# A change to a kernel

A Trainium2 kernel in raw Bass for eight cores. Each change is traced through the code before it is run; then its result is given, and at the end why.

## The inputs

From the reference program:

~~~python
kernel_name = 'mk_recurrent_d1_jaxref_1024_9f5075'
def setup_inputs(seed: int = 0):
    np.random.seed(seed)
    _w = jnp.asarray
    def _L0_attn_setup():
        import jax, jax.numpy as jnp
        import numpy as np
        DECAY_MIN = 0.9
        DECAY_MAX = 0.999
        def _reference_tuple_inner(x, Wq, Wk, Wv, Wo, bo, Wg, bg, decay_param):
            B, L, D = x.shape
            M = Wq.shape[1]
            decay = DECAY_MIN + jax.nn.sigmoid(decay_param) * (DECAY_MAX - DECAY_MIN)
            q = x @ Wq
            k = x @ Wk
            v = x @ Wv
            gates = jax.nn.sigmoid(x @ Wg + bg)[..., 0]
            S0 = jnp.zeros((B, M, M), x.dtype)
            def scan_fn(S, inp):
                q_t, k_t, v_t, g_t = inp
                gk = k_t * g_t[:, None]
                gv = v_t * g_t[:, None]
                S = decay * S + gk[:, :, None] * gv[:, None, :]
                out_t = jnp.einsum('bd,bde->be', q_t, S)
                return (S, out_t)
            S_final, outs = jax.lax.scan(scan_fn, S0, (q.transpose(1, 0, 2), k.transpose(1, 0, 2), v.transpose(1, 0, 2), gates.T))
            outs = outs.transpose(1, 0, 2)
            y = outs @ Wo + bo
            return (y, S_final)
        key = jax.random.key(seed)
        ks = jax.random.split(key, 6)
        B, L, D, M = (8, 4096, 1024, 64)
        s = 0.02
        return {'x': jax.random.normal(ks[0], (B, L, D), jnp.float32), 'Wq': jax.random.normal(ks[1], (D, M), jnp.float32) * s, 'Wk': jax.random.normal(ks[2], (D, M), jnp.float32) * s, 'Wv': jax.random.normal(ks[3], (D, M), jnp.float32) * s, 'Wo': jax.random.normal(ks[4], (M, D), jnp.float32) * s, 'bo': jnp.zeros((D,), jnp.float32), 'Wg': jax.random.normal(ks[5], (D, 1), jnp.float32) * s, 'bg': jnp.zeros((1,), jnp.float32), 'decay_param': jnp.full((1,), 0.5, jnp.float32)}
    _L0_attn_in = _L0_attn_setup()
    def _L0_ffn_setup():
        import jax, jax.numpy as jnp
        import numpy as np
        DIM = 1024
        HIDDEN = 3072
        SCALE = 1.0 / 127.0
        def _dequant(w_int, dtype):
            return w_int.astype(dtype) * jnp.asarray(SCALE, dtype)
        key = jax.random.key(seed)
        k_x, k_g, k_u, k_d = jax.random.split(key, 4)
        x = jax.random.normal(k_x, (4, 2048, DIM), dtype=jnp.float32)
        w_gate = jax.random.randint(k_g, (HIDDEN, DIM), -127, 128, dtype=jnp.int32)
        w_up = jax.random.randint(k_u, (HIDDEN, DIM), -127, 128, dtype=jnp.int32)
        w_down = jax.random.randint(k_d, (DIM, HIDDEN), -127, 128, dtype=jnp.int32)
        return {'x': x, 'w_gate': w_gate, 'w_up': w_up, 'w_down': w_down}
    _L0_ffn_in = _L0_ffn_setup()
    _d = {
        "L0_attn_x": _L0_attn_in["x"],
        "L0_attn_Wq": _L0_attn_in["Wq"],
        "L0_attn_Wk": _L0_attn_in["Wk"],
        "L0_attn_Wv": _L0_attn_in["Wv"],
        "L0_attn_Wo": _L0_attn_in["Wo"],
        "L0_attn_bo": _L0_attn_in["bo"],
        "L0_attn_Wg": _L0_attn_in["Wg"],
        "L0_attn_bg": _L0_attn_in["bg"],
        "L0_attn_decay_param": _L0_attn_in["decay_param"],
        "L0_ffn_w_gate": _L0_ffn_in["w_gate"],
        "L0_ffn_w_up": _L0_ffn_in["w_up"],
        "L0_ffn_w_down": _L0_ffn_in["w_down"],
    }
    _x0 = _d["L0_attn_x"]
    _d["L0_attn_x"] = jax.random.normal(jax.random.fold_in(jax.random.key(seed), 1), (4, 4096, 1024), dtype=_x0.dtype)
    del _x0
    return _d
~~~

## The kernel

This version passes the check below. Parts that the changes do not touch are left out, as marked.

~~~python
import numpy as np
import ml_dtypes
from contextlib import ExitStack
import concourse.bass as bass
import concourse.mybir as mybir
from concourse.bass_utils import run_bass_kernel_spmd
F32 = mybir.dt.float32
F16 = mybir.dt.float16
BF16 = mybir.dt.bfloat16
I32 = mybir.dt.int32
AF = mybir.ActivationFunctionType
OP = mybir.AluOpType
D = 1024
M = 64
H = 3072
N = 2048
NH = N // 2
NCH = N // 128
HCH = NCH // 2
NDC = D // 128
NHC = H // 128
WC = 194
NXS = 4
NGU = 5
NPAIR = NHC // 2
NCST = 64 + 192 + 4 + NCH + 2
QS = float(np.float32(1.0 / 127.0))
HS = 2.0 ** -7
EPS = 1e-5
DECAY_MIN, DECAY_MAX = 0.9, 0.999
SIDE = ("tr", "cw", "kvg", "qkT", "px", "S0", "score", "recur")
PLAIN = [(0, 0), (1, 0), (0, 1), (1, 1)]
DSEQ = [(0, 1), (0, 5), (0, 2), (0, 6), (1, 1), (0, 7), (0, 3), (0, 4), (1, 5), (1, 6), (1, 2), (1, 7), (1, 3), (1, 4)]
# ... lines 34 to 36 left out
    for k, (P, m) in enumerate(DSEQ[28 * half:28 * half + 28]):
        p = P % 4
        sums = lambda *which: [("SD", (P + 1, i)) for i in which] if p < 3 else []
# ... lines 40 to 79 left out
def stage_order():
# ... lines 81 to 133 left out
    hooks = {0: [("recur", 4)], 1: [("score", 5), ("mask", 5)], 4: [("recur", 5), ("score", 6), ("mask", 6)],
             6: [("recur", 6), ("score", 7), ("mask", 7)], 8: [("recur", 7)]}
    hook = lambda k: hooks.setdefault(k, [])
    at = (7, 8, 9, 11, 12, 13, 15, 16)
    normed = [k + 2 for k in at]
# ... lines 139 to 175 left out
def build_nc():
    nc = bass.Bass("TRN2", target_bir_lowering=False)
    xpfm = nc.dram_tensor("xpfm", [8, 128, NDC * 256], F32, kind="ExternalInput").ap()
    xtm = nc.dram_tensor("xtm", [N, D], F32, kind="ExternalInput").ap()
    wall = nc.dram_tensor("wall", [128, NDC * WC], F32, kind="ExternalInput").ap()
    wob = nc.dram_tensor("wob", [M + 1, D], F32, kind="ExternalInput").ap()
    wgu = nc.dram_tensor("wgu", [NHC, 128, 2048], I32, kind="ExternalInput").ap()
    wdt = nc.dram_tensor("wdt", [NHC, 128, 1024], I32, kind="ExternalInput").ap()
    cst = nc.dram_tensor("cst", [128, NCST], F32, kind="ExternalInput").ap()
    out = nc.dram_tensor("out", [N, D], F32, kind="ExternalOutput").ap()
    order = stage_order()
    with ExitStack() as stack:
        E_ = stack.enter_context
        sb = lambda name, shape, dt: E_(nc.sbuf_tensor(name, shape, dt))
# ... lines 190 to 234 left out
        xp = [t[:].bitcast(BF16) for t in xr]
        sg = [sg_all[:, 512 * i:512 * i + 512] for i in range(3)]
        id16 = con[:, 0:64].bitcast(F16)
        idb, tril, mean_w = (con[:, 64 * i:64 * i + 64].bitcast(BF16) for i in range(1, 4))
# ... lines 239 to 241 left out
        bank = [E_(nc.psum_tensor(f"bank{i}", [128, 512], F32)) for i in range(8)]
        W_A, W_B, W_D = bank[4:6], bank[0:2], bank[2:4]
        sem = lambda name: E_(nc.semaphore(name))
# ... lines 245 to 247 left out
        ld_x = [sem(f"ld_x{i}") for i in range(8)]
        ld_xp = [sem(f"ld_xp{i}") for i in range(2)]
        ld_gate = [sem(f"ld_gate{i}") for i in range(NGU)]
        ld_up = [sem(f"ld_up{i}") for i in range(NGU)]
        ld_wd = [sem(f"ld_wd{i}") for i in range(2)]
        ld_tc = [sem(f"ld_tc{i}") for i in range(3)]
        ld_res = [sem(f"ld_res{i}") for i in range(2)]
        st_out = [sem(f"st_out{i}") for i in range(2)]
        pe_cw = sem("pe_cw")
        pe_tr = sem("pe_tr")
        pe_kvg = sem("pe_kvg")
        pe_qkT = sem("pe_qkT")
        pe_px = sem("pe_px")
        pe_S0 = sem("pe_S0")
        pe_score = sem("pe_score")
        pe_recur = sem("pe_recur")
        pe_gate = sem("pe_gate")
        pe_up = sem("pe_up")
        pe_m1 = sem("pe_m1")
        pe_m2 = sem("pe_m2")
        pe_m3 = sem("pe_m3")
        pe_m4 = sem("pe_m4")
        pe_m5 = sem("pe_m5")
        pe_m6 = sem("pe_m6")
        pe_m7 = sem("pe_m7")
        pe_wo = sem("pe_wo")
        pe_dprod = sem("pe_dprod")
        act_norm = sem("act_norm")
        act_xnT = sem("act_xnT")
        act_qkT = sem("act_qkT")
        act_pxsq = sem("act_pxsq")
        act_silu = sem("act_silu")
        act_seed = sem("act_seed")
        act_final = sem("act_final")
        act_dseed = sem("act_dseed")
        dve_const = sem("dve_const")
        dve_dcy = sem("dve_dcy")
        dve_cw = sem("dve_cw")
        dve_bst = sem("dve_bst")
        dve_mv = sem("dve_mv")
        dve_ve = sem("dve_ve")
        dve_xnT = sem("dve_xnT")
        dve_kvg = sem("dve_kvg")
        dve_zn = sem("dve_zn")
        dve_gate = sem("dve_gate")
        dve_kvs = sem("dve_kvs")
        dve_su = sem("dve_su")
        dve_px = sem("dve_px")
        dve_pstep = sem("dve_pstep")
        dve_pve = sem("dve_pve")
        dve_pzn = sem("dve_pzn")
        dve_kvp = sem("dve_kvp")
        dve_S0 = sem("dve_S0")
        dve_mask = sem("dve_mask")
        dve_state = sem("dve_state")
# ... lines 303 to 320 left out
        def x_tile(i):
            if 4 <= i < 8:
                return wd[:, (i + 4) * 2048:(i + 5) * 2048].bitcast(F32)
            return xs[i % NXS][:]
        def x_landed(i):
            return (ld_x[i], 16) if i < 8 else (ld_x[i % NXS], 16 * (i // NXS))
        def xnT_by_act(i):
            return i in (1, 6) or i >= 8
        def xnT_done(i):
            if xnT_by_act(i):
                return act_xnT, sum(xnT_by_act(j) for j in range(i + 1))
            return dve_xnT, sum(not xnT_by_act(j) for j in range(i + 1))
        def read_out(stage, i):
            if stage == "tr":
                return xnT_done(i)
            sem_of = {"cw": dve_cw, "kvg": dve_kvg, "qkT": act_qkT, "px": dve_px, "S0": dve_S0,
                      "score": dve_mask, "recur": dve_state}
            return sem_of[stage], i + 1
        side_bank, side_free, at = {}, {}, [None, None]
        for n, unit in enumerate(u for u in order if u[0] in SIDE and not (u[0] == "tr" and u[1] < 8)):
            side_bank[unit] = bank[6 + n % 2]
            if at[n % 2]:
# ... lines 343 to 346 left out
        def gu_loads(idx):
            return 16 * (idx // NGU + 1)
        def hcols(hc, n0, n):
            return slice(hc * NH + n0, hc * NH + n0 + n)
        DGROUP = ((0, 0), (1, 1), (0, 1), (1, 0))
        def dprod(P, m):
            return DSEQ.index((P, m)) + 1
        spare = [SD_home[0][:, 1536:2048], SD_home[1][:, 1536:2048], S_w[1][:, 512:1024], S_w[3][:, 512:1024]]
        def TD_home(half, i, d, n):
            if i == 1:
                return wd_cols(d, 1, n)
            if half == 0:
                if i == 2:
                    return xnT[:, d * 512:(d + n) * 512]
                if i == 3 and d >= 8:
                    return spare[d - 8]
                return gu[(4 + d // 4) % NGU if i == 3 else 1 + d // 4][:, d % 4 * 512:(d % 4 + n) * 512]
# ... lines 364 to 369 left out
        def TD_copy(i, d):
            return bass.AP(hT, 2 * d * NH + (i - 2) * 256, [[NHC * NH, 128], [NH, 2], [1, 256]])
        def TD_copied(P, i):
            return (i == 2 and P in (2, 3)) or (i in (3, 4) and P == 3)
        def wd_cols(hc, dh, n):
            if n == 1:
                return wd[:, hc * 1024 + dh * 512:hc * 1024 + dh * 512 + 512]
            return bass.AP(wd, hc * 1024 + dh * 512, [[NHC * 1024, 128], [1024, n], [1, 512]])
        def td_done(half, i):
            return ((6, 9, 12, 15), (6, 21, 24, 27))[half][i - 1]
        def sd_done(P, i):
            return 18 * (P // 4) + 4 * (P % 4) + 2 + i
        def SD_chunks(i, d, n):
            if i < 3:
                return SD_home[i - 1][:, d * 128:(d + n) * 128]
            return S_w[(2 if i == 3 else 0) + d // 8][:, d % 8 * 128:(d % 8 + n) * 128]
        def res_added(f):
            return (pool_res, f + 1) if f < 16 else (dve_res, f - 15)
        D_A, D_B, D_D = bank[4:6], bank[0], bank[2]
        D_WO = [bank[1], bank[3], bank[1], bank[3]]
        block = stack.enter_context(nc.Block())
        @block.tensor
        def _(pe):
            def gate(k):
# ... lines 394 to 402 left out
                for dc in range(NDC):
                    mm = pe.matmul(out=bank[2 * (k % 3)][:], lhsT=gu[hc % NGU][:, dc * 128:(dc + 1) * 128],
                                   rhs=xnT[:, dc * NH + nh * 512:dc * NH + nh * 512 + 512],
                                   start=(dc == 0), stop=(dc == NDC - 1))
                mm.then_inc(pe_gate, 1)
            def up(k):
                hc, nh = PLAIN[k]
                if nh == 0:
                    pe.wait_ge(ld_up[hc % NGU], gu_loads(hc))
                for dc in range(NDC):
                    mm = pe.matmul(out=bank[2 * (k % 3) + 1][:],
                                   lhsT=gu[hc % NGU][:, 1024 + dc * 128:1024 + (dc + 1) * 128],
                                   rhs=xnT[:, dc * NH + nh * 512:dc * NH + nh * 512 + 512],
                                   start=(dc == 0), stop=(dc == NDC - 1))
                mm.then_inc(pe_up, 1)
            def product(out, weight, moving, start):
                for d in range(4):
                    mm = pe.matmul(out=out[:], lhsT=weight(d), rhs=moving(d), start=(start and d == 0),
                                   stop=(d == 3), skip_group_check=True)
                return mm
            def win(k):
                g, q = k // 4, k % 4
                w, half, first = g - 1, g // NPAIR, g in (1, NPAIR)
                buf = [gu[(2 * g + i) % NGU] for i in range(2)]
                A = lambda m, r, c: lambda d: buf[r - 1][:, m * 1024 + (4 * c - 4 + d) * 128:
                                                         m * 1024 + (4 * c - 3 + d) * 128]
                B = lambda r, c: lambda d: xnT[:, (4 * r - 4 + d) * NH + (c - 1) * 512:
                                               (4 * r - 4 + d) * NH + c * 512]
                S = lambda i, m: lambda d: S_w[i - 1][:, m * 512 + d * 128:m * 512 + (d + 1) * 128]
                T = lambda i: lambda d: T_w[i - 1][:, d * 512:(d + 1) * 512]
                if q == 0:
# ... lines 434 to 436 left out
                    else:
                        pe.wait_ge(act_silu, 4 * g)
                    product(W_A[0], A(0, 1, 1), B(1, 1), True).then_inc(pe_m1, 1)
                    product(W_D[0], S(1, 0), T(1), True).then_inc(pe_m5, 1)
                    if g == NPAIR:
                        pe.wait_ge(act_final, 16)
                        pe.wait_ge(dve_sg, 16)
                    else:
                        pe.wait_ge(dve_h, 4 * g)
                    product(W_A[1], A(1, 1, 1), B(1, 1), True).then_inc(pe_m1, 1)
                    product(W_D[1], S(1, 1), T(1), True).then_inc(pe_m5, 1)
                elif q == 1:
                    pe.wait_ge(dve_S, 4 * w + 2)
                    pe.wait_ge(act_seed, 4 * w + 1)
                    product(W_A[0], S(2, 0), T(2), False).then_inc(pe_m6, 1)
                    product(W_B[0], A(0, 1, 2), B(2, 1), False).then_inc(pe_m2, 1)
                    pe.wait_ge(act_seed, 4 * w + 3)
                    product(W_A[1], S(2, 1), T(2), False).then_inc(pe_m6, 1)
                    product(W_B[1], A(1, 1, 2), B(2, 1), False).then_inc(pe_m2, 1)
                elif q == 2:
                    if first:
                        pe.wait_ge(dve_S, 4 * w + 4)
                    pe.wait_ge(dve_add, 4 * w + 1)
                    product(W_A[0], S(3, 0), T(3), False).then_inc(pe_m7, 1)
                    product(W_D[0], S(4, 0), B(2, 2), False).then_inc(pe_m3, 1)
                    pe.wait_ge(dve_add, 4 * w + 2)
                    product(W_A[1], S(3, 1), T(3), False).then_inc(pe_m7, 1)
                else:
                    if first:
                        pe.wait_ge(dve_T, 4 * half + 4)
                    pe.wait_ge(dve_add, 4 * w + 3)
                    product(W_A[0], A(0, 2, 2), T(4), False).then_inc(pe_m4, 1)
                    product(W_D[1], S(4, 1), B(2, 2), False).then_inc(pe_m3, 1)
                    pe.wait_ge(dve_add, 4 * w + 4)
                    product(W_A[1], A(1, 2, 2), T(4), False).then_inc(pe_m4, 1)
            def dproduct(out, h, w, start, d0=0, d1=12):
                for d in range(d0, d1):
                    mm = pe.matmul(out=out[:], lhsT=h(d), rhs=w(d), start=(start and d == 0),
                                   stop=(d == 11), skip_group_check=True)
                return mm
            def wo_product(P, n):
                r, dh = DGROUP[n]
                f, c = 4 * P + n, 2 * P + r
                if f == 0:
                    pe.wait_ge(ld_wo, 16)
                if f >= 2:
                    pe.wait_ge(dve_sg, f - 1)
                pe.wait_ge(dve_state, c + 1)
                pe.matmul(out=D_WO[n][:], lhsT=outsa[:, c % 8 * 128:(c % 8 + 1) * 128],
                          rhs=wo[:, dh * 512:(dh + 1) * 512], start=True, stop=True).then_inc(pe_wo, 1)
            def dp(P, m):
                half, p = P // 4, P % 4
                hblk = lambda r, c: lambda d: hT[:, hcols(12 * (c - 1) + d, (2 * p + r - 1) * 128, 128)]
                wblk = lambda r: lambda d: wd_cols(12 * (r - 1) + d, r - 1, 1)
                B21 = lambda d: wd_cols(12 + d, 0, 1)
                sums = lambda i: lambda d: SD_chunks(i, d, 1)
                tsum = lambda i: lambda d: TD_copy(i, d) if TD_copied(P, i) else TD_home(half, i, d, 1)
                A = D_A[p % 2]
                if m == 1:
                    if p == 0:
                        pe.wait_ge(act_silu, 4 * NPAIR * (half + 1))
                    elif p >= 2:
                        pe.wait_ge(act_final, 4 * P - 4)
                    if P == 0:
                        pe.wait_ge(ld_wd[0], 16 * 12)
                        pe.wait_ge(ld_wd[1], 16 * 12)
                    mm = dproduct(A, hblk(1, 1), wblk(1), True)
                elif m == 5:
                    if p == 0:
                        pe.wait_ge(dve_h, 4 * NPAIR * (half + 1))
                        pe.wait_ge(dve_TD, td_done(half, 1))
                    else:
                        pe.wait_ge(act_final, 4 * P - 1)
                    pe.wait_ge(dve_SD, sd_done(P, 1))
                    mm = dproduct(D_D, sums(1), tsum(1), True)
                elif m == 6:
                    pe.wait_ge(act_dseed, 2 * P + 1)
                    if p == 0:
                        pe.wait_ge(dve_TD, td_done(half, 2))
                    elif P == 2:
                        pe.wait_ge(ld_tc[0], 16)
                    pe.wait_ge(dve_SD, sd_done(P, 2))
                    mm = dproduct(A, sums(2), tsum(2), False)
                elif m == 2:
                    pe.wait_ge(act_dseed, 2 * P + 1)
                    mm = dproduct(D_B, hblk(1, 2), B21, False)
                elif m == 7:
                    pe.wait_ge(dve_dadd, 2 * P + 1)
                    if p == 0:
                        pe.wait_ge(dve_TD, td_done(half, 3))
                    elif P == 3:
                        pe.wait_ge(ld_tc[1], 16 * 6)
                    pe.wait_ge(dve_SD, sd_done(P, 3))
                    mm = dproduct(A, sums(3), tsum(3), False)
                elif m == 3:
                    pe.wait_ge(dve_SD, sd_done(P, 4))
                    mm = dproduct(D_D, sums(4), wblk(2), False)
                else:
                    pe.wait_ge(dve_dadd, 2 * P + 2)
                    if p == 0:
                        pe.wait_ge(dve_TD, td_done(half, 4))
                    elif P == 3:
                        pe.wait_ge(ld_tc[2], 16 * 3)
                    dproduct(A, hblk(2, 2), tsum(4), False, 0, 6)
                    wo_product(P, 3)
                    mm = dproduct(A, hblk(2, 2), tsum(4), False, 6, 12)
                mm.then_inc(pe_dprod, 1)
            pe.wait_ge(ld_const, 16)
            for stage, i in order:
                ps = side_bank.get((stage, i))
                if (stage, i) in side_free:
                    pe.wait_ge(*side_free[stage, i])
                if stage == "warm":
                    for n in range(i):
                        pe.matmul(out=bank[7][:, 0:384], lhsT=idb, rhs=kbf, start=True, stop=True)
                elif stage == "tr":
                    if 4 <= i < 8:
                        pe.wait_ge(*xnT_done(i - 2))
                    pe.wait_ge(act_norm, i + 1)
                    for dc in range(NDC):
                        mm = pe.transpose(out=ps.bitcast(F16)[:, dc * 128:(dc + 1) * 128],
                                          in_=xnt[i % 2][:, dc * 128:(dc + 1) * 128],
                                          identity=id16)
                    mm.then_inc(pe_tr, 1)
                elif stage == "cw":
                    for dc in range(NDC):
                        mm = pe.matmul(out=ps[:, 0:129], lhsT=mean_w,
                                       rhs=wa[:, dc * WC:dc * WC + 129],
                                       start=(dc == 0), stop=(dc == NDC - 1))
                    mm.then_inc(pe_cw, 1)
                elif stage == "kvg":
                    if i == 0:
                        pe.wait_ge(ld_wa, 16)
                    pe.wait_ge(*xnT_done(i))
                    for dc in range(NDC):
                        c0 = dc * NH + (i % 8) * 128
                        mm = pe.matmul(out=ps[:, 0:WC], lhsT=xnT[:, c0:c0 + 128],
                                       rhs=wa[:, dc * WC:(dc + 1) * WC],
                                       start=(dc == 0), stop=(dc == NDC - 1))
                    mm.then_inc(pe_kvg, 1)
                elif stage == "qkT":
                    c = i % 8
# ... lines 579 to 583 left out
                elif stage == "px":
# ... lines 585 to 592 left out
                    for dc in range(NDC):
                        mm = pe.matmul(out=ps[:, 130:131], lhsT=xpsq[i % 2][:, dc * 128:(dc + 1) * 128],
                                       rhs=wa[:, 129:130],
                                       start=(dc == 0), stop=(dc == NDC - 1))
                    mm.then_inc(pe_px, 1)
                elif stage == "S0":
                    pe.wait_ge(dve_kvp, 2)
                    for cc in range(NCH):
                        mm = pe.matmul(out=ps[:, 0:M], lhsT=kvp[:, cc * 128:(cc + 1) * 128],
                                       rhs=kvp[:, cc * 128 + 64:(cc + 1) * 128],
                                       start=(cc == 0), stop=(cc == NCH - 1))
                    mm.then_inc(pe_S0, 1)
                elif stage == "score":
                    c = i % 8
# ... lines 607 to 609 left out
                    pe.matmul(out=ps[:, 0:128], lhsT=qkT[:, c * 256 + 128:(c + 1) * 256],
                              rhs=qkT[:, c * 256:c * 256 + 128],
                              start=True, stop=True).then_inc(pe_score, 1)
                elif stage == "recur":
                    c = i % 8
# ... lines 615 to 621 left out
                    pe.matmul(out=ps[:, 0:128], lhsT=kvs[:, c * 128 + 64:(c + 1) * 128 + 64], rhs=pt[i % 2][:],
                              start=True, stop=False)
                    pe.matmul(out=ps[:, 0:128], lhsT=S_bf[i % 2][:],
                              rhs=qkT[:, c * 256:c * 256 + 128], start=False, stop=True)
                    pe.matmul(out=ps[:, 128:192], lhsT=kvs[:, c * 128:(c + 1) * 128],
                              rhs=kvs[:, c * 128 + 64:(c + 1) * 128],
                              start=True, stop=True).then_inc(pe_recur, 1)
                elif stage == "gate":
                    gate(i)
# ... lines 631 to 636 left out
                elif stage == "wo":
                    wo_product(*i)
        @block.vector
        def _(v):
            def B_blk(r, c):
                return bass.AP(xnT, (4 * r - 4) * NH + (c - 1) * 512, [[NDC * NH, 128], [NH, 4], [1, 512]])
            def A_blk(g, r, c):
                return bass.AP(gu[(2 * g + r - 1) % NGU], (4 * c - 4) * 128,
                               [[2048, 128], [1024, 2], [1, 512]])
            def wait_weights(g, r):
                idx = 2 * g + r - 1
                v.wait_ge(ld_gate[idx % NGU], gu_loads(idx))
                v.wait_ge(ld_up[idx % NGU], gu_loads(idx))
            def S1(g):
                wait_weights(g, 1)
                wait_weights(g, 2)
                v.tensor_tensor(out=S_w[0][:], in0=A_blk(g, 2, 1), in1=A_blk(g, 2, 2),
                                op=OP.add).then_inc(dve_S, 1)
            def S2(g):
                v.wait_ge(dve_S, 4 * (g - 1) + 1)
                v.tensor_tensor(out=S_w[1][:], in0=S_w[0][:], in1=A_blk(g, 1, 1),
                                op=OP.subtract).then_inc(dve_S, 1)
            def S3(g):
                v.tensor_tensor(out=S_w[2][:], in0=A_blk(g, 1, 1), in1=A_blk(g, 2, 1),
                                op=OP.subtract).then_inc(dve_S, 1)
            def S4(g):
                v.wait_ge(dve_S, 4 * (g - 1) + 2)
                v.tensor_tensor(out=S_w[3][:], in0=A_blk(g, 1, 2), in1=S_w[1][:],
                                op=OP.subtract).then_inc(dve_S, 1)
            def h_of(g, r, c, up, silu):
                v.scalar_tensor_tensor(out=hT[:, hcols((2 * g + r - 1) % NHC, (c - 1) * 512, 512)],
                                       in0=up, scalar=QS * HS, in1=silu, op0=OP.mult,
                                       op1=OP.mult).then_inc(dve_h, 1)
            def h_blk(P, r, c, d, n):
                return bass.AP(hT, (12 * (c - 1) + d) * NH + (2 * (P % 4) + r - 1) * 128,
                               [[NHC * NH, 128], [NH, n], [1, 128]])
            def SD_1(P, d, n):
                v.tensor_tensor(out=SD_chunks(1, d, n), in0=h_blk(P, 2, 1, d, n), in1=h_blk(P, 2, 2, d, n),
                                op=OP.add).then_inc(dve_SD, 1)
            def SD_2(P, d, n):
                v.tensor_tensor(out=SD_chunks(2, d, n), in0=SD_chunks(1, d, n), in1=h_blk(P, 1, 1, d, n),
                                op=OP.subtract).then_inc(dve_SD, 1)
            def SD_3(P):
                for d, n in ((0, 8), (8, 4)):
                    op = v.tensor_tensor(out=SD_chunks(3, d, n), in0=h_blk(P, 1, 1, d, n), in1=h_blk(P, 2, 1, d, n),
                                         op=OP.subtract)
                op.then_inc(dve_SD, 1)
            def SD_4(P):
                v.wait_ge(dve_SD, sd_done(P, 2))
                for d, n in ((0, 8), (8, 4)):
                    op = v.tensor_tensor(out=SD_chunks(4, d, n), in0=h_blk(P, 1, 2, d, n), in1=SD_chunks(2, d, n),
                                         op=OP.subtract)
                op.then_inc(dve_SD, 1)
            def SD_sum(P, i):
                if i == 1:
                    v.wait_ge(pe_dprod, dprod(P - 1, 5))
                    SD_1(P, 0, 12)
                elif i == 2:
                    v.wait_ge(pe_dprod, dprod(P - 1, 6))
                    v.wait_ge(dve_SD, sd_done(P, 1))
                    SD_2(P, 0, 12)
                elif i == 3:
                    if P % 4:
                        v.wait_ge(pe_dprod, dprod(P - 1, 7))
                    else:
                        v.wait_ge(pe_m3, 2 * (NPAIR * (P // 4 + 1) - 1))
                    SD_3(P)
                else:
                    if P % 4:
                        v.wait_ge(pe_dprod, dprod(P - 1, 3))
                    SD_4(P)
            def TD_sum(half, i, n):
# ... lines 709 to 730 left out
                        op = v.tensor_tensor(out=TD_home(half, 3, d, c), in0=TD_home(half, 2, d, c),
                                             in1=wd_cols(d, 0, c), op=OP.subtract)
                    op.then_inc(dve_TD, 1)
                else:
                    v.wait_ge(pe_m4, 2 * (NPAIR * (half + 1) - 1))
                    d, c = 4 * n, 4
                    v.tensor_tensor(out=TD_home(half, 4, d, c), in0=wd_cols(12 + d, 0, c), in1=TD_home(half, 2, d, c),
                                    op=OP.subtract).then_inc(dve_TD, 1)
            def add_C12(P):
                v.wait_ge(act_dseed, 2 * P + 2)
                v.wait_ge(pe_dprod, dprod(P, 6))
                v.tensor_tensor(out=D_D[:], in0=D_A[P % 2][:], in1=m5[P % 2][:], op=OP.add).then_inc(dve_dadd, 1)
            def add_C22(P):
                v.wait_ge(pe_dprod, dprod(P, 7))
                v.tensor_tensor(out=m5[P % 2][:], in0=D_A[P % 2][:], in1=m5[P % 2][:],
                                op=OP.add).then_inc(dve_dadd, 1)
            def dfin(P, n):
                r, dh = DGROUP[n]
                f, chunk, cols = 4 * P + n, 2 * P + r, slice(dh * 512, (dh + 1) * 512)
                if f == 31:
                    v.wait_ge(pe_wo, 32)
                    v.wait_ge(ld_res[r], 16 * 8)
                    parts = [slice(0, 256), slice(256, 512)]
                    for k, part in enumerate(parts):
                        v.wait_ge(act_final, 32 + k)
                        v.tensor_tensor(out=sg[f % 3][:, part], in0=sg[f % 3][:, part], in1=D_WO[n][:, part],
                                        op=OP.mult).then_inc(dve_sg, 1)
                    for k, part in enumerate(parts):
                        v.wait_ge(dve_sg, 32 + k)
                        v.tensor_tensor(out=xr[r][:, dh * 512:(dh + 1) * 512][:, part], in0=sg[f % 3][:, part],
                                        in1=xr[r][:, dh * 512:(dh + 1) * 512][:, part],
                                        op=OP.add).then_inc(dve_res, 1)
                    return
                v.wait_ge(act_final, f + 1)
                v.wait_ge(pe_wo, f + 1)
                v.tensor_tensor(out=sg[f % 3], in0=sg[f % 3], in1=D_WO[n][:], op=OP.mult).then_inc(dve_sg, 1)
                if P >= 4:
                    v.wait_ge(ld_res[r], 16 * (chunk // 2 + 1))
                    v.wait_ge(dve_sg, f + 1)
                    v.tensor_tensor(out=xr[r][:, cols], in0=sg[f % 3], in1=xr[r][:, cols],
                                    op=OP.add).then_inc(dve_res, 1)
            def T_sum(half, i):
                out, in0, in1 = ((T_w[0], B_blk(1, 2), B_blk(1, 1)), (T_w[1], B_blk(2, 2), T_w[0]),
                                 (T_w[2], B_blk(2, 2), B_blk(1, 2)), (T_w[3], B_blk(2, 1), T_w[1]))[i]
                if i in (1, 3):
                    v.wait_ge(dve_T, 4 * half + (1 if i == 1 else 2))
                v.tensor_tensor(out=out, in0=in0, in1=in1, op=OP.subtract).then_inc(dve_T, 1)
            v.memset(econst[:], float(np.exp(-1.0)))
            v.memset(outsa[M:M + 1, :], 1.0)
            v.memset(mhalf[:], -0.5).then_inc(dve_const, 1)
            for stage, i in order:
                ps = side_bank.get((stage, i))
                if stage == "stats":
                    v.wait_ge(*x_landed(i))
                    v.bn_stats(out=bst[i % 2][:, 0:6], in_=x_tile(i)[:, 0:512])
# ... lines 786 to 790 left out
                    v.tensor_scalar(out=ve[:, i:i + 1], in0=mv[:, 2 * i + 1:2 * i + 2], scalar1=EPS,
                                    scalar2=None, op0=OP.add).then_inc(dve_ve, 1)
                elif stage == "ev" and not xnT_by_act(i):
                    v.wait_ge(pe_tr, i + 1)
                    v.tensor_copy(out=bass.AP(xnT, (i % 8) * 128, [[NDC * NH, 128], [NH, NDC], [1, 128]]),
# ... lines 796 to 824 left out
                elif stage == "gates_1":
                    hs = slice(8 * i, 8 * i + 8)
                    v.wait_ge(pool_e, i + 1)
                    v.tensor_scalar(out=e8[2][:], in0=e8[1][:], scalar1=1.0, scalar2=None,
# ... lines 829 to 836 left out
                elif stage in ("kvs_v", "kvs_k"):
                    to_s = lambda c0: bass.AP(kvs, c0, [[HCH * 128 + 64, 128], [128, HCH], [1, 64]])
                    of_qkv = lambda c0: bass.AP(qkv, c0, [[HCH * 192, 128], [192, HCH], [1, 64]])
                    per_token = lambda t: bass.AP(t, 8 * i, [[NCH, 128], [1, HCH], [0, 64]])
                    if stage == "kvs_v":
                        v.wait_ge(dve_gate, 3 * i + 3)
# ... lines 843 to 859 left out
                elif stage == "px_gates_0":
                    sums = bass.AP(su, 0, [[2 * NCH, 128], [2, NCH]])
                    squares = bass.AP(su, 1, [[2 * NCH, 128], [2, NCH]])
                    v.wait_ge(dve_px, NCH)
                    v.tensor_scalar(out=t16[0][:], in0=sums, scalar1=1.0 / D, scalar2=None,
                                    op0=OP.mult).then_inc(dve_pstep, 1)
                    v.wait_ge(dve_pstep, 1)
# ... lines 867 to 921 left out
                elif stage == "h":
# ... lines 923 to 925 left out
                    v.scalar_tensor_tensor(out=hT[:, hcols(hc, nh * 512, 512)],
                                           in0=bank[2 * (i % 3) + 1][:], scalar=QS * HS,
                                           in1=sg[i % 2], op0=OP.mult,
                                           op1=OP.mult).then_inc(dve_h, 1)
                elif stage == "TS_0":
# ... lines 931 to 946 left out
                elif stage == "S_half":
                    if i == 0:
                        v.wait_ge(pe_dprod, dprod(3, 3))
                        S1(NPAIR)
                        S2(NPAIR)
# ... lines 952 to 954 left out
                elif stage == "win":
# ... lines 956 to 958 left out
                    if q == 1:
# ... lines 960 to 965 left out
                        v.wait_ge(pe_m2, 2 * w + 2)
                        h_of(g, 1, 1, W_B[1][:], sg[0])
                    elif q == 2:
                        for m in range(2):
# ... lines 970 to 972 left out
                    elif q == 3:
# ... lines 974 to 977 left out
                        v.wait_ge(dve_add, 4 * w + 4)
                        h_of(g, 2, 2, m5[1][:], sg[1])
                        v.wait_ge(act_silu, 4 * g + 3)
                        v.wait_ge(pe_m3, 2 * w + 2)
                        h_of(g, 1, 2, W_D[1][:], sg[2])
                        v.wait_ge(act_silu, 4 * g + 4)
                        v.wait_ge(pe_m4, 2 * w + 2)
                        h_of(g, 2, 1, W_A[1][:], sg[0])
                        if following:
                            S2(g + 1)
# ... lines 988 to 991 left out
                elif stage == "SD_early":
                    P, k = i
                    if k == 1:
                        if P == 0:
                            v.wait_ge(pe_px, NCH)
                        else:
                            v.wait_ge(pe_dprod, 28)
                        v.wait_ge(dve_h, 4 * (NPAIR * (P // 4 + 1) - 2))
                        SD_1(P, 0, 8)
                    else:
                        if P == 0:
                            v.wait_ge(pe_S0, 1)
                        v.wait_ge(dve_SD, 18 * (P // 4) + 1)
                        SD_2(P, 0, 8)
                elif stage == "SD_late":
                    P, k = i
                    if k == 1:
                        v.wait_ge(dve_h, 4 * NPAIR * (P // 4 + 1))
                        SD_1(P, 8, 4)
                    else:
                        v.wait_ge(dve_SD, 18 * (P // 4) + 3)
                        SD_2(P, 8, 4)
                elif stage == "SD":
                    SD_sum(*i)
                elif stage == "addD":
                    add_C12(i)
                elif stage == "addM":
                    add_C22(i)
                elif stage == "dfin":
                    dfin(*i)
        @block.scalar
        def _(s):
            def dsilu(P, n):
                f = 4 * P + n
                if n == 1:
                    s.wait_ge(dve_dadd, 2 * P + 2)
                else:
                    s.wait_ge(pe_dprod, dprod(P, (2, 0, 3, 4)[n]))
                if f >= 3:
                    s.wait_ge(*res_added(f - 3))
                if f == 31:
                    for part in (slice(0, 256), slice(256, 512)):
                        s.activation(out=sg[f % 3][:, part], in_=D_A[P % 2][:, part], func=AF.Silu,
                                     scale=QS / HS).then_inc(act_final, 1)
                    return
                s.activation(out=sg[f % 3], in_=(D_B, m5[P % 2], D_D, D_A[P % 2])[n][:], func=AF.Silu,
                             scale=QS / HS).then_inc(act_final, 1)
            s.dma_start(out=con[:], in_=cst).then_inc(ld_const, 16)
            s.wait_ge(dve_const, 1)
            s.activation(out=tscr[:], in_=mhalf[:], func=AF.Silu)
            for stage, i in order:
                ps = side_bank.get((stage, i))
                if stage == "norm":
                    s.wait_ge(pool_nb, i + 1)
                    if i >= 2:
                        s.wait_ge(pe_tr, i - 1)
                    s.activation(out=xnt[i % 2], in_=x_tile(i), func=AF.Identity,
                                 scale=rs[:, i:i + 1], bias=nb[:, i:i + 1]).then_inc(act_norm, 1)
                elif stage == "ev" and xnT_by_act(i):
                    s.wait_ge(pe_tr, i + 1)
                    if i == 8:
                        s.wait_ge(pe_dprod, dprod(1, 6))
                        s.wait_ge(ld_tc[0], 16)
                    s.activation(out=bass.AP(xnT, (i % 8) * 128, [[NDC * NH, 128], [NH, NDC], [1, 128]]),
                                 in_=side_bank["tr", i].bitcast(F16)[:], func=AF.Copy).then_inc(act_xnT, 1)
                elif stage == "qkT":
                    c = i % 8
                    s.wait_ge(pe_qkT, i + 1)
                    s.activation(out=qkT[0:M, c * 256:(c + 1) * 256], in_=ps.bitcast(BF16)[0:M, 0:256],
                                 func=AF.Copy).then_inc(act_qkT, 1)
                elif stage == "px_sq":
                    t = i // 2
                    if i % 2 == 0:
# ... lines 1065 to 1067 left out
                    s.activation(out=xpsq[i % 2], in_=xp[t % 2][:, i % 2 * 1024:i % 2 * 1024 + 1024],
                                 func=AF.Square).then_inc(act_pxsq, 1)
                elif stage == "plain":
                    s.wait_ge(pe_gate, i + 1)
                    if i >= 2:
                        s.wait_ge(dve_h, i - 1)
                    s.activation(out=sg[i % 2], in_=bank[2 * (i % 3)][:], func=AF.Silu,
                                 scale=QS).then_inc(act_silu, 1)
                elif stage == "win":
                    g, q = i // 4, i % 4
                    w = g - 1
                    if q == 0:
                        for m in range(2):
                            if g == NPAIR and m == 1:
                                s.wait_ge(dve_sg, 15)
                            s.wait_ge(pe_m1, 2 * w + m + 1)
                            s.activation(out=W_B[m][:], in_=W_A[m][:],
                                         func=AF.Copy).then_inc(act_seed, 1)
                            s.wait_ge(pe_m5, 2 * w + m + 1)
                            s.activation(out=m5[m][:], in_=W_D[m][:],
                                         func=AF.Copy).then_inc(act_seed, 1)
                    elif q == 1:
                        if g == NPAIR:
                            s.wait_ge(*res_added(15))
                        s.wait_ge(pe_m2, 2 * w + 1)
                        s.activation(out=sg[0], in_=W_B[0][:], func=AF.Silu,
                                     scale=QS).then_inc(act_silu, 1)
                    elif q == 2:
                        s.wait_ge(dve_add, 4 * w + 3)
                        s.activation(out=sg[1], in_=m5[0][:], func=AF.Silu,
                                     scale=QS).then_inc(act_silu, 1)
                        s.wait_ge(pe_m3, 2 * w + 1)
                        s.activation(out=sg[2], in_=W_D[0][:], func=AF.Silu,
                                     scale=QS).then_inc(act_silu, 1)
                    else:
                        s.wait_ge(pe_m4, 2 * w + 1)
                        s.activation(out=sg[0], in_=W_A[0][:], func=AF.Silu,
                                     scale=QS).then_inc(act_silu, 1)
                elif stage == "dB":
                    s.wait_ge(pe_dprod, dprod(i, 1))
                    if i > 0:
                        s.wait_ge(act_final, 4 * i - 3)
                    s.activation(out=D_B[:], in_=D_A[i % 2][:], func=AF.Copy).then_inc(act_dseed, 1)
                elif stage == "dm5":
                    s.wait_ge(pe_dprod, dprod(i, 5))
                    s.activation(out=m5[i % 2][:], in_=D_D[:], func=AF.Copy).then_inc(act_dseed, 1)
                elif stage == "dsilu":
                    dsilu(*i)
                elif stage == "x_load" and i >= 12:
                    s.wait_ge(act_norm, i - NXS + 1)
                    s.dma_start(out=x_tile(i), in_=xtm[i * 128:(i + 1) * 128, :]).then_inc(x_landed(i)[0], 16)
                elif stage == "tcopy_act":
                    s.wait_ge(pe_dprod, dprod(0, 4))
                    s.dma_start(out=bass.AP(hT, 0, [[NHC * NH, 128], [NH, 24], [1, 256]]),
                                in_=TD_home(0, 2, 0, 12)).then_inc(ld_tc[0], 16)
        @block.gpsimd
        def _(g):
            def load_gate(idx):
                g.dma_start(out=gu[idx % NGU][:, 0:1024],
                            in_=wgu[idx % NHC][:, 0:1024]).then_inc(ld_gate[idx % NGU], 16)
            def load_up(idx):
                g.dma_start(out=gu[idx % NGU][:, 1024:2048],
                            in_=wgu[idx % NHC][:, 1024:2048]).then_inc(ld_up[idx % NGU], 16)
            for stage, i in order:
# ... lines 1132 to 1190 left out
                elif stage == "gu_pre":
                    if i == 24:
                        g.wait_ge(pe_dprod, dprod(2, 7))
                        g.wait_ge(ld_tc[1], 16 * 6)
                    elif i == 26:
                        g.wait_ge(pe_dprod, dprod(2, 4))
                        g.wait_ge(ld_tc[2], 16 * 3)
                    load_gate(i)
# ... lines 1199 to 1222 left out
        def _(y):
            for stage, i in order:
# ... lines 1225 to 1250 left out
                elif stage == "tcopy":
                    y.wait_ge(pe_dprod, dprod(i, 4))
                    homes = {1: [(0, 4), (4, 4), (8, 1), (9, 1), (10, 1), (11, 1)], 2: [(0, 4), (4, 4), (8, 4)]}[i]
                    for d, n in homes:
# ... lines 1255 to 1259 left out
_CACHE = {}
def _get_nc():
    if "nc" not in _CACHE:
        nc = build_nc()
        nc.finalize()
        _CACHE["nc"] = nc
    return _CACHE["nc"]
# ... lines 1267 to 1310 left out
    for core in range(8):
# ... lines 1312 to 1334 left out
    for core in range(8):
# ... lines 1336 to 1339 left out
~~~

## The check

Each version is built for the chip and then run in the instruction-level simulator with its race detector on. The run must end, and the outputs must be finite and agree with the reference within bounds. A version can fail by a data race, a semaphore race, a deadlock, NaN or inf, wrong values, a read of memory that it has not written, or a refusal by the build. The simulator fills memory that was never written with NaN and refuses most reads of bytes that still belong to an earlier tile.

## Change 1, to the kernel above

~~~diff
--- before.py
+++ after.py
@@ -272,6 +272,8 @@
         pe_m7 = sem("pe_m7")
         pe_wo = sem("pe_wo")
         pe_dprod = sem("pe_dprod")
+        pe_last = sem("pe_last")
+        act_split = sem("act_split")
         act_norm = sem("act_norm")
         act_xnT = sem("act_xnT")
         act_qkT = sem("act_qkT")
@@ -471,7 +473,7 @@
                     product(W_A[1], A(1, 2, 2), T(4), False).then_inc(pe_m4, 1)
             def dproduct(out, h, w, start, d0=0, d1=12):
                 for d in range(d0, d1):
-                    mm = pe.matmul(out=out[:], lhsT=h(d), rhs=w(d), start=(start and d == 0),
+                    mm = pe.matmul(out=out, lhsT=h(d), rhs=w(d), start=(start and d == 0),
                                    stop=(d == 11), skip_group_check=True)
                 return mm
             def wo_product(P, n):
@@ -500,7 +502,7 @@
                     if P == 0:
                         pe.wait_ge(ld_wd[0], 16 * 12)
                         pe.wait_ge(ld_wd[1], 16 * 12)
-                    mm = dproduct(A, hblk(1, 1), wblk(1), True)
+                    mm = dproduct(A[:], hblk(1, 1), wblk(1), True)
                 elif m == 5:
                     if p == 0:
                         pe.wait_ge(dve_h, 4 * NPAIR * (half + 1))
@@ -508,7 +510,7 @@
                     else:
                         pe.wait_ge(act_final, 4 * P - 1)
                     pe.wait_ge(dve_SD, sd_done(P, 1))
-                    mm = dproduct(D_D, sums(1), tsum(1), True)
+                    mm = dproduct(D_D[:], sums(1), tsum(1), True)
                 elif m == 6:
                     pe.wait_ge(act_dseed, 2 * P + 1)
                     if p == 0:
@@ -516,10 +518,10 @@
                     elif P == 2:
                         pe.wait_ge(ld_tc[0], 16)
                     pe.wait_ge(dve_SD, sd_done(P, 2))
-                    mm = dproduct(A, sums(2), tsum(2), False)
+                    mm = dproduct(A[:], sums(2), tsum(2), False)
                 elif m == 2:
                     pe.wait_ge(act_dseed, 2 * P + 1)
-                    mm = dproduct(D_B, hblk(1, 2), B21, False)
+                    mm = dproduct(D_B[:], hblk(1, 2), B21, False)
                 elif m == 7:
                     pe.wait_ge(dve_dadd, 2 * P + 1)
                     if p == 0:
@@ -527,19 +529,29 @@
                     elif P == 3:
                         pe.wait_ge(ld_tc[1], 16 * 6)
                     pe.wait_ge(dve_SD, sd_done(P, 3))
-                    mm = dproduct(A, sums(3), tsum(3), False)
+                    mm = dproduct(A[:], sums(3), tsum(3), False)
                 elif m == 3:
                     pe.wait_ge(dve_SD, sd_done(P, 4))
-                    mm = dproduct(D_D, sums(4), wblk(2), False)
+                    mm = dproduct(D_D[:], sums(4), wblk(2), False)
                 else:
                     pe.wait_ge(dve_dadd, 2 * P + 2)
                     if p == 0:
                         pe.wait_ge(dve_TD, td_done(half, 4))
                     elif P == 3:
                         pe.wait_ge(ld_tc[2], 16 * 3)
-                    dproduct(A, hblk(2, 2), tsum(4), False, 0, 6)
-                    wo_product(P, 3)
-                    mm = dproduct(A, hblk(2, 2), tsum(4), False, 6, 12)
+                    if P == 7:
+                        for k in range(2):
+                            part = slice(256 * k, 256 * k + 256)
+                            if k == 0:
+                                pe.wait_ge(act_split, 1)
+                            mm = dproduct(D_A[1 - k][:, part], hblk(2, 2), lambda d: tsum(4)(d)[:, part], False)
+                            if k == 0:
+                                mm.then_inc(pe_last, 1)
+                                wo_product(P, 3)
+                    else:
+                        dproduct(A[:], hblk(2, 2), tsum(4), False, 0, 6)
+                        wo_product(P, 3)
+                        mm = dproduct(A[:], hblk(2, 2), tsum(4), False, 6, 12)
                 mm.then_inc(pe_dprod, 1)
             pe.wait_ge(ld_const, 16)
             for stage, i in order:
@@ -755,7 +767,6 @@
                         v.wait_ge(act_final, 32 + k)
                         v.tensor_tensor(out=sg[f % 3][:, part], in0=sg[f % 3][:, part], in1=D_WO[n][:, part],
                                         op=OP.mult).then_inc(dve_sg, 1)
-                    for k, part in enumerate(parts):
                         v.wait_ge(dve_sg, 32 + k)
                         v.tensor_tensor(out=xr[r][:, dh * 512:(dh + 1) * 512][:, part], in0=sg[f % 3][:, part],
                                         in1=xr[r][:, dh * 512:(dh + 1) * 512][:, part],
@@ -1025,15 +1036,22 @@
                 f = 4 * P + n
                 if n == 1:
                     s.wait_ge(dve_dadd, 2 * P + 2)
+                elif f == 31:
+                    s.wait_ge(pe_last, 1)
                 else:
                     s.wait_ge(pe_dprod, dprod(P, (2, 0, 3, 4)[n]))
                 if f >= 3:
                     s.wait_ge(*res_added(f - 3))
                 if f == 31:
-                    for part in (slice(0, 256), slice(256, 512)):
-                        s.activation(out=sg[f % 3][:, part], in_=D_A[P % 2][:, part], func=AF.Silu,
+                    for k, part in enumerate((slice(0, 256), slice(256, 512))):
+                        if k == 1:
+                            s.wait_ge(pe_dprod, dprod(7, 4))
+                        s.activation(out=sg[f % 3][:, part], in_=D_A[1 - k][:, part], func=AF.Silu,
                                      scale=QS / HS).then_inc(act_final, 1)
                     return
+                if f == 29:
+                    s.activation(out=D_A[0][:, 256:512], in_=D_A[1][:, 256:512],
+                                 func=AF.Copy).then_inc(act_split, 1)
                 s.activation(out=sg[f % 3], in_=(D_B, m5[P % 2], D_D, D_A[P % 2])[n][:], func=AF.Silu,
                              scale=QS / HS).then_inc(act_final, 1)
             s.dma_start(out=con[:], in_=cst).then_inc(ld_const, 16)
~~~

### Trace

1. The hunks, in order.
 - Two semaphores are added, `pe_last` and `act_split`.
 - `dproduct` passes `out=out` instead of `out=out[:]`; the callers for m = 1, 5, 6, 2, 7, 3 now pass `A[:]`, `D_D[:]` or `D_B[:]`.
 - In `dp`, m = 4, P = 7 becomes two 12-matmul column halves. k = 0 goes to `D_A[1][:, 0:256]` (bank 5), k = 1 to `D_A[0][:, 256:512]` (bank 4). `wo_product(7, 3)` sits between them, and k = 0 first waits `act_split` 1.
 - `dfin`, f = 31: one loop does multiply, wait and add per half.
 - `dsilu`: f = 31 waits `pe_last` 1, reads bank 5 for k = 0, then waits `pe_dprod` for (7,4) and reads bank 4 for k = 1. f = 29 first copies `D_A[1][:, 256:512]` into `D_A[0][:, 256:512]` and increments `act_split`.

2. The `out` argument. Every caller of `dproduct` now gives an access pattern: `A[:]`, `D_D[:]`, `D_B[:]`, or `D_A[1 - k][:, part]`. The other P of m = 4 use `A[:]` in both calls. No caller still passes a bare tensor, so these hunks leave P = 0 to 6 unchanged.

3. Shapes in the split. `lhsT` is 128 columns of `hT`, the moving operand is `tsum(4)(d)[:, part]` with 256 columns, and the output has 256 columns of one bank. `TD_copied(7, 4)` is false, since it needs P == 3, so the 3-D `TD_copy` pattern is not sliced here. `TD_home(1, 4, d, 1)` lies partly in left-out lines; its full form served as a 512-column operand. The lambda reads `part` at the call, inside the same trip, so late binding picks the right half.

4. Arithmetic. Before m = 4, bank 5 holds m1 + m6 + m7 of P = 7. The copy waits `dve_dadd` 2·7+2 = 16, given by `add_C22(7)`, which itself waits `pe_dprod` for (7,7). The copied half therefore contains all three products. k = 0 adds the fourth product to columns 0:256 in bank 5, and k = 1 adds it to columns 256:512 in bank 4. Column indices match in both, and the copy is fp32 to fp32.

5. Does `start=False` into bank 4 accumulate onto data ScalarE wrote? The Trainium skill's PSUM page says ScalarE writes neither set nor clear the written bits, and a matmul without the first flag adds only where the bit is set. Bank 4 was last cleared by m1 of P = 6, with `start=True` at d = 0 over 512 columns, which set all columns over all 128 partitions. m6, m7 and m4 of P = 6 followed without a start. The wo products go to `D_WO`, banks 1 and 3, and P = 7 uses bank 5. The bits in bank 4 are still set, so k = 1 adds. The same holds for bank 5 from m1 of P = 7. The seed survives.

6. Who else may touch bank 5 during the copy? PE's next write there is k = 0, held by `pe.wait_ge(act_split, 1)`. DVE's last read is `add_C22(7)`, finished at `dve_dadd` 16. PE's m3 of P = 7 writes bank 2. No collision on bank 5.

7. Who else may touch bank 4 during the copy? Its readers for P = 6 are `dB(6)` on ACT, `add_C12(6)` and `add_C22(6)` on DVE, and silu f = 27 on ACT. The DVE reads end before `dve_dadd` 14, below the 16 that the copy waits for. PE's m4 of P = 6 ended before f = 27 could start, by its `pe_dprod` wait.

8. Is f = 27's read of bank 4 ordered with the copy's write on the same ACT queue? The f = 29 waits are `dve_dadd` 16 and `res_added(26)`, that is `dve_res` 11; neither names `act_final` 28 directly. `dB` does carry a wait of ACT on its own `act_final` for a comparable reuse, so the question is real. The PSUM page says ScalarE is strict FIFO, and silu f = 28 lies between. A chain also exists if `dfin(6, 3)`, which waits `act_final` 28, comes before `addM` 7 on DVE. That order is in left-out lines. The visible part of `DSEQ` puts (P,4) before (P+1,5), (P+1,6) and (P+1,7), which makes it likely. This remains a small doubt.

9. PE deadlock at `act_split`? The copy comes just before silu f = 29, after the same waits: `add_C22(7)` needing (7,7), and `dve_res` 11. ACT's earlier f = 28 needs (7,2). In the old code `wo_product(7, 3)`, in the middle of m = 4, already waited `dve_sg` 30, which needs `act_final` 30, that is f = 29. So f = 29 never depended on a matmul of (7,4). `wo_product(7, 3)` still waits `dve_sg` 30 with `dfin(7, 1)` needing `pe_wo` 30, issued earlier on PE. No cycle.

10. The end on ACT. `pe_last` is incremented by the d = 11 matmul of k = 0. ACT then reads bank 5 while PE writes bank 3 and bank 4: different banks. k = 1 ends with `mm.then_inc(pe_dprod, 1)`, the last assigned `mm`, so `pe_dprod` counts once for (7,4). ACT waits that before reading bank 4. The f = 31 branch still waits `res_added(28)` before overwriting `sg[1]`.

11. The DVE loop. `dve_sg` is 31 after f = 30. k = 0: `act_final` 32, the multiply makes 32, wait 32, the add makes `dve_res` 16. k = 1: `act_final` 33, the multiply makes 33, wait 33, the add makes 17. The multiply reads bank 3, whose product is complete at `pe_wo` 32, while ACT uses banks 5 and 4. `pe_wo` 32 comes before k = 1 on PE, so DVE waits on nothing circular. The increments of `dve_res` keep their order and count.

12. Legality of the copy. ScalarE may read and write PSUM in fp32, and `dB` does the same kind of PSUM-to-PSUM copy. The later `m5[1]` read is outside the eight banks, which fill PSUM, so it adds no bank conflict. Nothing closes this as an error.

13. Weighing. The riskiest new access is the ACT write into bank 4 that PE then accumulates onto. It is closed toward PE by `pe.wait_ge(act_split, 1)`, toward DVE by `s.wait_ge(dve_dadd, 2 * P + 2)`, and in value by the bits set in P = 6. The only residue is the same-queue reuse after f = 27, which probably `dfin(6, 3)` covers. The forecast is that the version passes.

Verdict before the run: it passes the check (chance of passing: 86 in 100).

### Result

The version passed the check. It also gave the right result on a Trainium2 chip.

## Why change 1 passed

A near version failed with a data race:

~~~text
PsumBankConflict: PSUM bank conflict (core 0): Activation READ(bank5) and the earlier PE WRITE(bank5) both use PSUM bank 5, partitions 0-31, and nothing orders them: the earlier instruction is PE instruction #2734 and engine Activation is only synchronized with PE instructions through #2721.
Prior Instruction I-3396 :  PE Matmult out=[dt.float32@bank5_set+256:[[512, 128], [1, 256]]] in=[dt.float16@gu2_set+1792:[[2048, 128], [1, 256]], dt.float16@hT_set+24448:[[24576, 128], [1, 128]]] start_tensor_calc=False stop_tensor_calc=True tile_size=(128, 128) tile_position=(0, 0)  update:S[pe_dprod]++1
[cut]
~~~

From that version to this one:

~~~diff
--- before.py
+++ after.py
@@ -274,4 +274,5 @@
         pe_dprod = sem("pe_dprod")
         pe_last = sem("pe_last")
+        act_split = sem("act_split")
         act_norm = sem("act_norm")
         act_xnT = sem("act_xnT")
@@ -542,5 +543,7 @@
                         for k in range(2):
                             part = slice(256 * k, 256 * k + 256)
-                            mm = dproduct(A[:, part], hblk(2, 2), lambda d: tsum(4)(d)[:, part], False)
+                            if k == 0:
+                                pe.wait_ge(act_split, 1)
+                            mm = dproduct(D_A[1 - k][:, part], hblk(2, 2), lambda d: tsum(4)(d)[:, part], False)
                             if k == 0:
                                 mm.then_inc(pe_last, 1)
@@ -1044,7 +1047,10 @@
                         if k == 1:
                             s.wait_ge(pe_dprod, dprod(7, 4))
-                        s.activation(out=sg[f % 3][:, part], in_=D_A[P % 2][:, part], func=AF.Silu,
+                        s.activation(out=sg[f % 3][:, part], in_=D_A[1 - k][:, part], func=AF.Silu,
                                      scale=QS / HS).then_inc(act_final, 1)
                     return
+                if f == 29:
+                    s.activation(out=D_A[0][:, 256:512], in_=D_A[1][:, 256:512],
+                                 func=AF.Copy).then_inc(act_split, 1)
                 s.activation(out=sg[f % 3], in_=(D_B, m5[P % 2], D_D, D_A[P % 2])[n][:], func=AF.Silu,
                              scale=QS / HS).then_inc(act_final, 1)
~~~

The easiest place to break is the overlap at the end: ScalarE starts silu on the first half of f = 31 after `pe_last` 1, while TensorE still computes the second half. Two column halves of one bank are still one bank. The Trainium skill's PSUM page says engines collide per bank and 32-partition quadrant even at disjoint columns, and the message applies that rule.

The near version wrote both halves to `A[:, part]`, bank 5 for P = 7, and read `D_A[P % 2][:, part]`, also bank 5. Its message names the matmul at `bank5_set+256` that increments `pe_dprod`, the last one of k = 1. ScalarE was synchronized only through #2721, likely the matmul carrying `pe_last`: one wo matmul and twelve more give #2734.

The passing version uses `D_A[1 - k][:, part]` on both engines: k = 0 in bank 5, k = 1 in bank 4. The partial sum moves by the f = 29 copy, ordered by `pe.wait_ge(act_split, 1)`. Bank 4 kept its written bits from P = 6, so `start=False` adds to the copy. ScalarE reads bank 4 only after `pe_dprod` for (7,4).

The trace in hindsight. The forecast was right. Step 10 decided it, with "different banks" for ScalarE's read and TensorE's later writes; steps 4 and 5 close the value of the moved sum. Step 8 rested partly on left-out `down_stage` lines ("if `dfin(6, 3)`, which waits `act_final` 28, comes before `addM` 7"), as did "issued earlier on PE" in step 9; step 3 left `TD_home(1, 4, d, 1)` open. The pass settles the doubts of steps 3, 8 and 9 for the simulator, and the right result on the chip agrees. Step 13 ranked the copy into bank 4 as riskiest; the near run broke at the overlap that step 10 closes.

To carry over. When a last matmul group is split by columns so that another engine reads the first half early, check that the two halves lie in different PSUM banks. If a partial sum is moved to another bank by ScalarE, check that the written bits there are still set, so that matmuls without a start add to it.
